# A change to a kernel

A Trainium2 kernel in Tile for eight cores. Each change is traced through the code before it is run; then its result is given, and at the end why.

## The inputs

From the reference program:

~~~python
kernel_name = 'mk_metaformer_d1_conv_nchw256_0f2dba'
_drawn_inputs = setup_float32
def setup_float32(seed: int = 0):
    np.random.seed(seed)
    _w = jnp.asarray
    def _rec_inputs():
        import jax
        import jax.numpy as jnp
        _gk = jax.random.key(0)
        x = -0.0009896 + 1 * jax.random.normal(jax.random.fold_in(_gk, 1), (2, 256, 56, 56), jnp.float32)
        return x
    x = _rec_inputs()
    def _L0_conv_setup():
        import jax, jax.numpy as jnp
        import numpy as np
        K = 7
        NH = 8
        def _window_start(L, k):
            i = jnp.arange(L)
            return jnp.clip(i - k // 2, 0, L - k)
        key = jax.random.key(0)
        ks = jax.random.split(key, 5)
        B, C, H, W = (2, 256, 56, 56)
        return {'x': jax.random.normal(ks[0], (B, C, H, W), dtype=jnp.float32), 'w_qkv': jax.random.normal(ks[1], (3 * C, C), dtype=jnp.float32) * 0.02, 'b_qkv': jnp.zeros((3 * C,), dtype=jnp.float32), 'rpb': jax.random.normal(ks[2], (NH, 2 * K - 1, 2 * K - 1), dtype=jnp.float32) * 0.02, 'w_proj': jax.random.normal(ks[3], (C, C), dtype=jnp.float32) * 0.02, 'b_proj': jnp.zeros((C,), dtype=jnp.float32)}
    _L0_conv_all = _L0_conv_setup()
    _L0_conv_in = {k: v for k, v in _L0_conv_all.items() if k in ('w_qkv', 'b_qkv', 'rpb', 'w_proj', 'b_proj', )}
    del _L0_conv_all
    def _L0_ffn_setup():
        import jax, jax.numpy as jnp
        import numpy as np
        TOP_K = 2
        key = jax.random.key(0)
        ks = jax.random.split(key, 4)
        B, L, D, H, E = (8, 4096, 256, 1024, 8)
        s = 0.02
        return {'x': jax.random.normal(ks[0], (B, L, D), jnp.float32), 'Wg': jax.random.normal(ks[1], (D, E), jnp.float32) * s, 'bg': jnp.zeros((E,), jnp.float32), 'W1': jax.random.normal(ks[2], (E, D, H), jnp.float32) * s, 'b1': jnp.zeros((E, H), jnp.float32), 'W2': jax.random.normal(ks[3], (E, H, D), jnp.float32) * s, 'b2': jnp.zeros((E, D), jnp.float32)}
    _L0_ffn_all = _L0_ffn_setup()
    _L0_ffn_in = {k: v for k, v in _L0_ffn_all.items() if k in ('Wg', 'bg', 'W1', 'b1', 'W2', 'b2', )}
    del _L0_ffn_all
    return {
        "x": x,
        "L0_conv_w_qkv": _L0_conv_in["w_qkv"],
        "L0_conv_b_qkv": _L0_conv_in["b_qkv"],
        "L0_conv_rpb": _L0_conv_in["rpb"],
        "L0_conv_w_proj": _L0_conv_in["w_proj"],
        "L0_conv_b_proj": _L0_conv_in["b_proj"],
        "L0_ffn_Wg": _L0_ffn_in["Wg"],
        "L0_ffn_bg": _L0_ffn_in["bg"],
        "L0_ffn_W1": _L0_ffn_in["W1"],
        "L0_ffn_b1": _L0_ffn_in["b1"],
        "L0_ffn_W2": _L0_ffn_in["W2"],
        "L0_ffn_b2": _L0_ffn_in["b2"],
    }
def setup_float32(seed=0):
    import zlib
    import numpy as np
    out = dict(_drawn_inputs(seed))
    spreads = {'L0_conv_b_qkv': (0.0, 0.1),
     'L0_conv_b_proj': (0.0, 0.1),
     'L0_ffn_bg': (0.0, 0.1),
     'L0_ffn_b1': (0.0, 0.307),
     'L0_ffn_b2': (0.0, 0.1)}
    factors = {'L0_conv_w_qkv': 3.096, 'L0_conv_rpb': 28.237}
    for name, (base, spread) in spreads.items():
        noise = np.random.default_rng([zlib.crc32(name.encode()), seed]).standard_normal(out[name].shape)
        drawn = base * np.exp(spread * noise) if base else spread * noise
        out[name] = jnp.asarray(drawn.astype(out[name].dtype))
    for name, factor in factors.items():
        out[name] = (out[name] * factor).astype(out[name].dtype)
    return out
def setup_inputs():
    return {k: jnp.asarray(v).astype(jnp.bfloat16) for k, v in setup_float32(0).items()}
~~~

## The kernel

This version passes the check below. Parts that the changes do not touch are left out, as marked.

~~~python
import numpy as np
import ml_dtypes
import concourse.bass as bass
from concourse import mybir
from concourse.expressions_rust import smax, smin
F16 = mybir.dt.float16
U16 = mybir.dt.uint16
U32 = mybir.dt.uint32
I32 = mybir.dt.int32
F32 = mybir.dt.float32
BF16 = mybir.dt.bfloat16
ACTF = mybir.ActivationFunctionType
ALU = mybir.AluOpType
AX = mybir.AxisListType
NB = 19
KR, KC = 13, 9
NK = KR * KC
NQ = 21
NEG = -1.0e30
def block_cols():
    res = []
    for j in range(NB):
        q0 = min(3 * j, 53)
        c0 = min(max(3 * j - 3, 0), 47)
# ... lines 25 to 27 left out
PATS = [(0, 0), (3, 0), (51, 47), (53, 47)]
def const_tables():
    mask = np.full((8, 84, 4, NK), NEG, np.float32)
    for c in range(8):
        r0 = min(max(7 * c - 3, 0), 43)
        for pi, (q0, c0) in enumerate(PATS):
            for a in range(7):
                rs = min(max(7 * c + a - 3, 0), 49) - r0
                for b in range(3):
                    cs = min(max(q0 + b - 3, 0), 49) - c0
                    m = np.full((KR, KC), NEG, np.float32)
                    m[rs:rs + 7, cs:cs + 7] = 0.0
# ... lines 40 to 46 stand in the diff
    cf[:, 0:32] = np.tile(np.arange(8), 4)
    cf[56:, 24:32] = -1.0
# ... lines 49 to 65 stand in the diff
    nc = tc.nc
    out = outs[0]
    x = ins["x"]
# ... lines 69 to 84 stand in the diff
    qo = pid * 7 - r0
    why = "pid is in 0..7, so 7 pid - clip(7 pid - 3, 0, 43) is in 0..6"
    qo = nc.s_assert_within(qo, 0, 6, skip_runtime_bounds_check_because=why)
    boff = (6 - qo) * 13
    import contextlib
    with contextlib.ExitStack() as st:
        cp = st.enter_context(tc.tile_pool(name="const", bufs=1))
        big = st.enter_context(tc.tile_pool(name="big", bufs=1))
        wk = st.enter_context(tc.tile_pool(name="work", bufs=2))
        ps = st.enter_context(tc.tile_pool(name="psg", bufs=2, space=bass.MemoryType.PSUM))
        psS = st.enter_context(tc.tile_pool(name="psS", bufs=2, space=bass.MemoryType.PSUM))
# ... lines 96 to 130 stand in the diff
            nc.gpsimd.dma_start(out=exp_d[:, b, :, :], in_=bass.AP(tensor=rpb_d, offset=128 - 80 + b, ap=[[169, 8], [13, 7], [1, NBT]]))
        btab = cp.tile([84, 2, NBT], BF16, name="btab")
        for g in range(2):
            nc.gpsimd.dma_start(out=btab[:, g, :], in_=exp_d[g * 4:(g + 1) * 4].rearrange("h a b t -> (h a b) t"))
        mask = cp.tile([84, 4, NK], BF16, name="mask")
        nc.gpsimd.dma_start(out=mask[:], in_=mask_d[bass.ds(pid, 1), :, :, :].rearrange("o p a k -> (o p) a k"))
        wg = cp.tile([128, 2, 8], BF16, name="wg")
        nc.gpsimd.dma_start(out=wg[:], in_=ins["L0_ffn_Wg"][:, :].rearrange("(t p) e -> p t e", p=128))
        bg = cp.tile([1, 8], BF16, name="bg")
        nc.gpsimd.dma_start(out=bg[:], in_=ins["L0_ffn_bg"][:].rearrange("(o e) -> o e", o=1))
        b2 = cp.tile([8, 256], BF16, name="b2")
        nc.gpsimd.dma_start(out=b2[:], in_=ins["L0_ffn_b2"][:, :])
        w1 = big.tile([128, 8, 2, 1024], BF16, name="w1")
        w2 = big.tile([128, 8, 8, 256], BF16, name="w2")
        ones_m = cp.tile([128, 128], BF16, name="ones_m")
        nc.vector.memset(ones_m[:], 1.0 / 256)
        ones1 = cp.tile([1, 128], BF16, name="ones1")
        nc.vector.memset(ones1[:], 1.0)
        eps6 = cp.tile([128, 1], F32, name="eps6")
# ... lines 150 to 155 stand in the diff
        nc.vector.memset(ones_b[:], 1.0)
        c_zero8 = cp.tile([112, 8], F32, name="c_zero8")
        nc.vector.memset(c_zero8[:], 0.0)
        bpn = cp.tile([1, 256], BF16, name="bpn")
        nc.gpsimd.dma_start(out=bpn[:], in_=ins["L0_conv_b_proj"][:].rearrange("(o e) -> o e", o=1))
        cf = cp.tile([112, CF_N], F32, name="cf")
        nc.gpsimd.dma_start(out=cf[:], in_=cf_d[:, :])
        c_iota8 = cf[:, 0:32].rearrange("p (t e) -> p t e", e=8)
        c_e400 = cf[:, 32:64].rearrange("p (t e) -> p t e", e=8)
# ... lines 165 to 187 stand in the diff
            pt = psT.tile([128, 768], BF16, name="pt", tag="T")
            for t in range(6):
                nc.tensor.transpose(pt[:, t * 128:(t + 1) * 128], wq_n[:, t, ct * 128:(ct + 1) * 128], ident[:])
            nc.vector.tensor_copy(wqT[:, ct, :], pt[:])
        for ct in range(2):
            pt = psT.tile([128, 256], BF16, name="pt", tag="T")
            for t in range(2):
                nc.tensor.transpose(pt[:, t * 128:(t + 1) * 128], wp_n[:, t, ct * 128:(ct + 1) * 128], ident[:])
# ... lines 196 to 202 left out
        def layer_norm(img, ch):
            def src(ct):
# ... lines 205 to 222 left out
            nc.scalar.activation(rs[:], lv[:], ACTF.Exp, scale=-0.5)
            for ct in range(2):
                nc.vector.tensor_tensor(out=xn[:, ct, img, ch * 364:(ch + 1) * 364].rearrange("p (w h) -> p h w", h=13),
                                        in0=xc[:, ct, :].rearrange("p (h w) -> p h w", w=28), in1=rs[:].rearrange("p (h w) -> p h w", w=28), op=ALU.mult)
        xn = big.tile([128, 2, 2, 728], BF16, name="xn", tag="D")
        for img in range(2):
            for ch in range(2):
# ... lines 230 to 237 stand in the diff
        nc.vector.tensor_scalar(bqs[:], biasT[:, 64:66], 32 ** -0.5, None, ALU.mult)
        vblk = big.tile([NK, 2, 17, 256], BF16, name="vblk", tag="A")
        for img in range(2):
            vsb = wk.tile([VT, 7, 256], BF16, name="vsb", tag="B")
            for t in range(7):
                pv = ps.tile([VT, 256], F32, name="pvv", tag="g")
                for ct in range(2):
                    nc.tensor.matmul(pv[:], lhsT=xn[:, ct, img, t * VT:(t + 1) * VT], rhs=wqT[:, ct, 512:768], start=ct == 0, stop=ct == 1)
# ... lines 246 to 252 stand in the diff
                    pk = ps.tile([128, 364], F32, name="pk", tag="g")
                    for ct in range(2):
                        nc.tensor.matmul(pk[:], lhsT=wqT[:, ct, 256 + g * 128:256 + (g + 1) * 128], rhs=xn[:, ct, img, sl], start=ct == 0, stop=ct == 1)
                    nc.vector.tensor_scalar(kT[:, g, img, sl], pk[:], biasT[:, 66 + g:67 + g], None, ALU.add)
                pq = ps.tile([128, 392], F32, name="pq", tag="g")
                for ct in range(2):
                    nc.tensor.matmul(pq[:].rearrange("p (w a) -> p w a", a=7), lhsT=wqT[:, ct, g * 128:(g + 1) * 128], rhs=xn[:, ct, img, :].rearrange("p (w h) -> p w h", h=13)[:, :, bass.ds(qo, 7)], start=ct == 0, stop=ct == 1)
                nc.scalar.activation(qT[:, g, img, :], pq[:], ACTF.Identity, bias=bqs[:, g:g + 1], scale=32 ** -0.5)
                for h in range(4):
                    hp = slice(32 * h, 32 * h + 32)
                    dstv = qbd[hp, g, img, :, h * 21:(h + 1) * 21]
# ... lines 264 to 271 stand in the diff
        bpr = cp.tile([1, 256], BF16, name="bpr")
        pb = ps.tile([1, 256], F32, name="pbr", tag="g")
        for ct in range(2):
            nc.tensor.matmul(pb[:], lhsT=bv16[:, ct:ct + 1], rhs=wpT[:, ct, :], start=ct == 0, stop=False)
        nc.tensor.matmul(pb[:], lhsT=ones1[:, 0:1], rhs=bpn[:], start=False, stop=True)
        nc.vector.tensor_copy(bpr[:], pb[:])
# ... lines 278 to 284 stand in the diff
                po = psO.tile([128, NB, NQ], F32, name="po", tag="o")
                for j0 in range(0, NB, 4):
                    js = list(range(j0, min(j0 + 4, NB)))
                    n = len(js)
                    pS = psS.tile([84, 4, NK], F32, name="pS", tag="S")
                    for i, j in enumerate(js):
                        q0, c0, pat = blocks[j]
                        nc.tensor.matmul(pS[:, i, :], lhsT=flp[:], rhs=bm[:, g, pat, :], start=True, stop=False)
# ... lines 293 to 309 left out
                    for i, j in enumerate(js):
                        jv = min(max(j, 1), 17) - 1
                        for h in range(4):
                            c = g * 128 + h * 32
                            nc.tensor.matmul(po[32 * h:32 * h + 32, j, :], lhsT=vblk[:, img, jv, c:c + 32], rhs=PT[:, i, h * 21:(h + 1) * 21],
                                             start=True, stop=True, tile_position=(0, 32 * h))
# ... lines 316 to 440 stand in the diff
        every = big.tile([128, 2, 8, 784], BF16, name="every", tag="A")
        pys = []
        for ct in range(2):
            py = psO.tile([128, CAP], F32, name="py%d" % ct, tag="o")
# ... lines 445 to 483 stand in the diff
                pf = ps.tile([128, 392], F32, name="pf", tag="g")
                for g in range(2):
                    nc.tensor.matmul(pf[:], lhsT=wpT[:, g, cs], rhs=oT[:, g, img, 0:392], start=g == 0, stop=False)
# ... lines 487 to 493 stand in the diff
                cc.wait_inc(recv, 16, acquire=[every[:, img]])
# ... lines 495 to 497 stand in the diff
~~~

## The check

Each version is built for the chip and then run in the instruction-level simulator with its race detector on. The run must end, and the outputs must be finite and agree with the reference within bounds. A version can fail by a data race, a semaphore race, a deadlock, NaN or inf, wrong values, a read of memory that it has not written, or a refusal by the build. The simulator fills memory that was never written with NaN and refuses most reads of bytes that still belong to an earlier tile. Tile gives a tile its slot at its first write; tiles of one tag take their slots in the order in which the code first writes them, while other ready work may be reordered; a deadlock over slots is found when the kernel is built. The race detector takes semaphore waits and drains, with what follows from them, as order. Queue order serves between TensorE's matmuls and transposes, except in the row-tile case below; on another engine it does not order a compute instruction's write after an earlier compute instruction's read, whatever the distance. It also counts as data races, when nothing orders them, two engines on one PSUM bank and 32-partition quadrant, reads included; two matmuls from different row tiles of one tiling mode into one bank and quadrant; and two Pool instructions in which different Q7 cores both read or both write the same 16 partitions, the cores being counted from each operand's start partition. A wait on an engine's compute instruction covers its earlier compute instructions. Most reads of SBUF or PSUM bytes last written under another tensor's name are refused, padding included.

## Change 1, to the kernel above

~~~diff
--- before.py
+++ after.py
@@ -40,7 +40,8 @@
                     for h in range(4):
                         mask[c, h * 21 + 20 - (b * 7 + a), pi] = m.T.reshape(-1)
     return mask
-CF_N, CH_N = 71, 464
+CF_N, CH_N = 71, 2760
+CB_N = 128 + 84 + 224
 def route_consts():
     p = np.arange(112)
     cf = np.zeros((112, CF_N), np.float32)
@@ -49,17 +50,20 @@
     cf[:, 32:64] = np.tile(np.arange(8) * 400, 4)
     cf[:, 64:71] = 2.0 * (p[:, None] // 16 == np.arange(7)[None])
     ch = np.zeros((112, CH_N), np.float16)
-    ch[:, 0:128] = np.arange(128) % 16
-    ch[:, 128:328] = np.arange(200)
-    ch[:, 328:336] = np.tile(2 * (p[:, None] + 112 * np.arange(4)[None]), (1, 2))
-    ch[56:, 331] = 0
-    ch[56:, 335] = 0
-    ch[:, 336:464] = (p[:, None] % 16 == np.arange(128)[None] % 16)
-    ct = np.zeros((112, 336), np.float32)
-    ct[:, 0:112] = p[:, None] < p[None]
-    ct[:, 112:224] = 1.0
-    ct[:, 224:336] = 1.0
-    return cf, ch, ct
+    ch[:, 0:1024] = np.repeat(np.arange(128) % 16, 8)
+    ch[:, 1024:2624] = np.repeat(np.arange(200) * 16, 8)
+    ch[:, 2624:2632] = np.tile(2 * (p[:, None] + 112 * np.arange(4)[None]), (1, 2))
+    ch[56:, 2627] = 0
+    ch[56:, 2631] = 0
+    ch[:, 2632:2760] = (p[:, None] % 16 == np.arange(128)[None] % 16)
+    cb = np.zeros((128, CB_N), np.float32)
+    cb[:, 0:128] = np.eye(128)
+    for h in range(4):
+        for q in range(21):
+            cb[h * 21 + 20 - q, 128 + h * 21 + q] = 1.0
+    cb[0:112, 212:324] = p[:, None] < p[None]
+    cb[0:112, 324:436] = 1.0
+    return cf, ch, cb
 def input_shard_spec():
     return {}
 def kernel(tc, ins, outs):
@@ -69,16 +73,10 @@
     blocks = block_cols()
     bf = ml_dtypes.bfloat16
     mask_d = nc.inline_tensor(const_tables().astype(bf), name="maskc")
-    ident_d = nc.inline_tensor(np.eye(128).astype(bf), name="identc")
-    flip = np.zeros((84, 84), np.float32)
-    for h in range(4):
-        for q in range(21):
-            flip[h * 21 + 20 - q, h * 21 + q] = 1.0
-    flip_d = nc.inline_tensor(flip.astype(bf), name="flipc")
-    cf_c, ch_c, ct_c = route_consts()
+    cf_c, ch_c, cb_c = route_consts()
     cf_d = nc.inline_tensor(cf_c, name="cfc")
     ch_d = nc.inline_tensor(ch_c, name="chc")
-    ct_d = nc.inline_tensor(ct_c.astype(bf), name="ctc")
+    cb_d = nc.inline_tensor(cb_c.astype(bf), name="cbc")
     rpb_d = nc.dram_tensor("rpbpad", [128 + 1352 + 256], BF16)
     pid = nc.partition_id()
     r0 = smin(smax(pid * 7 - 3, 0), 43)
@@ -96,35 +94,39 @@
         psT = st.enter_context(tc.tile_pool(name="psT", bufs=2, space=bass.MemoryType.PSUM))
         psO = st.enter_context(tc.tile_pool(name="psO", bufs=2, space=bass.MemoryType.PSUM))
         nc.scalar.preload_act_table_set("natural_log_exp_and_others")
-        xw = big.tile([128, 2, 2, 728], BF16, name="xw", tag="C")
-        for img in range(2):
-            for ct in range(2):
-                eng = nc.sync if img == 0 else nc.scalar
-                eng.dma_start(out=xw[:, ct, img, :].rearrange("p (h w) -> p h w", w=56),
-                              in_=x[img, ct * 128:(ct + 1) * 128, bass.ds(r0, KR), :])
-        ident = cp.tile([128, 128], BF16, name="ident")
-        nc.scalar.dma_start(out=ident[:], in_=ident_d[:, :])
-        flp = cp.tile([84, 84], BF16, name="flp")
-        nc.scalar.dma_start(out=flp[:], in_=flip_d[:, :])
-        wq_n = big.tile([128, 6, 256], BF16, name="wq_n", tag="Q")
-        nc.sync.dma_start(out=wq_n[:], in_=ins["L0_conv_w_qkv"][:, :].rearrange("(t p) c -> p t c", p=128))
-        wp_n = big.tile([128, 2, 256], BF16, name="wp_n")
-        nc.scalar.dma_start(out=wp_n[:], in_=ins["L0_conv_w_proj"][:, :].rearrange("(t p) c -> p t c", p=128))
-        bias_n = cp.tile([72, 128], BF16, name="bias_n")
-        nc.scalar.dma_start(out=bias_n[0:64, :], in_=ins["L0_ffn_b1"][:, :].rearrange("e (t p) -> (e t) p", p=128))
-        nc.scalar.dma_start(out=bias_n[64:70, :], in_=ins["L0_conv_b_qkv"][:].rearrange("(t p) -> t p", p=128))
-        nc.scalar.dma_start(out=bias_n[70:72, :], in_=ins["L0_conv_b_proj"][:].rearrange("(t p) -> t p", p=128))
-        xo = big.tile([128, 2, 2, 448], BF16, name="xo")
-        nc.gpsimd.memset(xo[:, :, :, 392:448], 0.0)
-        for img in range(2):
-            for ct in range(2):
-                nc.sync.dma_start(out=xo[:, ct, img, 0:392].rearrange("p (h w) -> p h w", w=56),
-                                  in_=x[img, ct * 128:(ct + 1) * 128, bass.ds(pid * 7, 7), :])
         zpad = cp.tile([1, 256], BF16, name="zpad")
         nc.vector.memset(zpad[:], 0.0)
         nc.gpsimd.dma_start(out=rpb_d[128:128 + 1352].rearrange("(n k) -> n k", k=169), in_=ins["L0_conv_rpb"][:, :, :].rearrange("n a b -> n (a b)"))
-        nc.scalar.dma_start(out=rpb_d[0:128].rearrange("(o k) -> o k", o=1), in_=zpad[:, 0:128])
-        nc.scalar.dma_start(out=rpb_d[1480:1736].rearrange("(o k) -> o k", o=1), in_=zpad[:])
+        nc.gpsimd.dma_start(out=rpb_d[0:128].rearrange("(o k) -> o k", o=1), in_=zpad[:, 0:128])
+        nc.gpsimd.dma_start(out=rpb_d[1480:1736].rearrange("(o k) -> o k", o=1), in_=zpad[:])
+        xw = big.tile([128, 2, 2, 728], BF16, name="xw", tag="C")
+        cb16 = cp.tile([128, CB_N], BF16, name="cb16")
+        wq_n = big.tile([128, 6, 256], BF16, name="wq_n", tag="Q")
+        for img in range(2):
+            for ct in range(2):
+                nc.sync.dma_start(out=xw[:, ct, img, :].rearrange("p (h w) -> p h w", w=56),
+                                  in_=x[img, ct * 128:(ct + 1) * 128, bass.ds(r0, KR), :])
+            if img == 0:
+                nc.sync.dma_start(out=cb16[:], in_=cb_d[:, :])
+                nc.sync.dma_start(out=wq_n[:], in_=ins["L0_conv_w_qkv"][:, :].rearrange("(t p) c -> p t c", p=128))
+        ident = cb16[:, 0:128]
+        flp = cb16[0:84, 128:212]
+        c_tri = cb16[0:112, 212:324]
+        c_val1 = cb16[0:112, 324:436]
+        bias_n = cp.tile([72, 128], BF16, name="bias_n")
+        nc.sync.dma_start(out=bias_n[64:70, :], in_=ins["L0_conv_b_qkv"][:].rearrange("(t p) -> t p", p=128))
+        nc.sync.dma_start(out=bias_n[70:72, :], in_=ins["L0_conv_b_proj"][:].rearrange("(t p) -> t p", p=128))
+        nc.sync.dma_start(out=bias_n[0:64, :], in_=ins["L0_ffn_b1"][:, :].rearrange("e (t p) -> (e t) p", p=128))
+        wp_n = big.tile([128, 2, 256], BF16, name="wp_n")
+        nc.sync.dma_start(out=wp_n[:], in_=ins["L0_conv_w_proj"][:, :].rearrange("(t p) c -> p t c", p=128))
+        xo = big.tile([128, 2, 2, 448], BF16, name="xo")
+        nc.gpsimd.memset(xo[:, :, :, 392:448], 0.0)
+        qbd = big.tile([128, 2, 2, NB, 84], BF16, name="qbd", tag="B")
+        nc.gpsimd.memset(qbd[:].rearrange("p a b c d -> p (a b c d)"), 0.0)
+        for img in range(2):
+            for ct in range(2):
+                nc.sync.dma_start(out=xo[:, ct, img, 0:392].rearrange("p (h w) -> p h w", w=56),
+                                  in_=x[img, ct * 128:(ct + 1) * 128, bass.ds(pid * 7, 7), :])
         NBT = 256
         exp_d = nc.dram_tensor("rpbexp", [8, 3, 7, NBT], BF16)
         for b in range(3):
@@ -150,6 +152,8 @@
         nc.vector.memset(eps6[:], 1e-6)
         mhalf = cp.tile([128, 4], F32, name="mhalf")
         nc.vector.memset(mhalf[:], -0.5)
+        cexp = cp.tile([128, 4], F32, name="cexp")
+        nc.vector.memset(cexp[:], float(np.e))
         ones1w = cp.tile([1, 392], BF16, name="ones1w")
         nc.vector.memset(ones1w[:], 1.0)
         ones_b = cp.tile([128, 128], BF16, name="ones_b")
@@ -165,23 +169,11 @@
         c_j7 = cf[:, 64:71]
         ch = cp.tile([112, CH_N], F16, name="ch")
         nc.gpsimd.dma_start(out=ch[:], in_=ch_d[:, :])
-        c_iota16 = ch[:, 0:128]
-        c_iotaq = ch[:, 128:328]
-        c_tok2 = ch[:, 328:336]
-        c_r16 = ch[:, 336:464]
-        ctri = cp.tile([112, 3 * 112], BF16, name="ctri")
-        nc.gpsimd.dma_start(out=ctri[:], in_=ct_d[:, :])
-        c_tri = ctri[:, 0:112]
-        c_val1 = ctri[:, 112:224]
-        c_valL = ctri[:, 224:336]
+        c_iota16 = ch[:, 0:1024].rearrange("p (m i) -> p m i", i=8)
+        c_iotaq = ch[:, 1024:2624].rearrange("p (m i) -> p m i", i=8)
+        c_tok2 = ch[:, 2624:2632]
+        c_r16 = ch[:, 2632:2760]
         b1g = cp.tile([128, 64], F32, name="b1g")
-        bm = cp.tile([84, 2, 4, NK], BF16, name="bm")
-        for g in range(2):
-            for pi, (q0, c0) in enumerate(PATS):
-                offc = 6 - (q0 - c0)
-                src = btab[:, g, bass.ds(boff + offc, 169)].rearrange("p (i j) -> p i j", j=13)[:, :, 0:9].rearrange("p i j -> p j i")
-                nc.vector.tensor_tensor(out=bm[:, g, pi, :].rearrange("p (j i) -> p j i", j=9), in0=src,
-                                        in1=mask[:, pi, :].rearrange("p (j i) -> p j i", j=9), op=ALU.add)
         wqT = big.tile([128, 2, 768], BF16, name="wqT")
         wpT = big.tile([128, 2, 256], BF16, name="wpT")
         for ct in range(2):
@@ -230,8 +222,6 @@
                 layer_norm(img, ch)
         kT = big.tile([128, 2, 2, 728], BF16, name="kT")
         qT = big.tile([128, 2, 2, 392], BF16, name="qT", tag="Q")
-        qbd = big.tile([128, 2, 2, NB, 84], BF16, name="qbd", tag="B")
-        nc.gpsimd.memset(qbd[:].rearrange("p a b c d -> p (a b c d)"), 0.0)
         vd = nc.dram_tensor("vscr", [2, 728, 256], BF16)
         VT = 104
         bqs = cp.tile([128, 2], F32, name="bqs")
@@ -246,7 +236,7 @@
                 nc.any.tensor_copy(vsb[:, t, :], pv[:])
             nc.sync.dma_start(out=vd[img].rearrange("(t p) c -> p t c", p=VT), in_=vsb[:])
             nc.sync.dma_start(out=vblk[:, img, 0:16, :], in_=bass.AP(tensor=vd, offset=img * 728 * 256, ap=[[256, NK], [39 * 256, 16], [1, 256]]))
-            nc.sync.dma_start(out=vblk[:, img, 16, :], in_=vd[img, 47 * 13:56 * 13, :])
+            vlast = nc.sync.dma_start(out=vblk[:, img, 16, :], in_=vd[img, 47 * 13:56 * 13, :])
             for g in range(2):
                 for ch in range(2):
                     sl = slice(ch * 364, (ch + 1) * 364)
@@ -264,8 +254,16 @@
                     nc.gpsimd.tensor_copy(dstv[:, 0:18], qT[hp, g, img, 0:378].rearrange("p (n q) -> p n q", q=21))
                     nc.gpsimd.tensor_copy(dstv[:, 18], qT[hp, g, img, 371:392])
         for e in range(8):
-            nc.sync.dma_start(out=w1[:, e, :, :], in_=ins["L0_ffn_W1"][e].rearrange("(t p) h -> p t h", p=128))
-            nc.sync.dma_start(out=w2[:, e, :, :], in_=ins["L0_ffn_W2"][e].rearrange("(t p) c -> p t c", p=128))
+            for wd in (nc.sync.dma_start(out=w1[:, e, :, :], in_=ins["L0_ffn_W1"][e].rearrange("(t p) h -> p t h", p=128)),
+                       nc.sync.dma_start(out=w2[:, e, :, :], in_=ins["L0_ffn_W2"][e].rearrange("(t p) c -> p t c", p=128))):
+                tc.add_manual_dep(wd.ins, vlast.ins.name, mybir.DependencyInfo(mybir.DependencyClass.Sync, mybir.DependencyReason.DATA), reason="weights after V")
+        bm = cp.tile([84, 2, 4, NK], BF16, name="bm")
+        for g in range(2):
+            for pi, (q0, c0) in enumerate(PATS):
+                offc = 6 - (q0 - c0)
+                src = btab[:, g, bass.ds(boff + offc, 169)].rearrange("p (i j) -> p i j", j=13)[:, :, 0:9].rearrange("p i j -> p j i")
+                nc.vector.tensor_tensor(out=bm[:, g, pi, :].rearrange("p (j i) -> p j i", j=9), in0=src,
+                                        in1=mask[:, pi, :].rearrange("p (j i) -> p j i", j=9), op=ALU.add)
         LAST_EXP = None
         oT = big.tile([128, 2, 2, 448], BF16, name="oT")
         nc.gpsimd.memset(oT[:, :, :, 392:448], 0.0)
@@ -278,7 +276,145 @@
         TT, NT = 112, 4
         TP = TT * NT
         CAP = 392
-        route = []
+        R, R2 = {}, {}
+        def post(img):
+            stats = wk.tile([TT, NT, 6], F32, name="stats", tag="stats")
+            mv = wk.tile([TT, NT, 2], F32, name="mv", tag="mv")
+            pps = []
+            for t in range(NT):
+                if t % 2 == 0:
+                    pp2 = ps.tile([TT, 2, 256], F32, name="pp", tag="g")
+                pp = pp2[:, t % 2, :]
+                pps.append(pp)
+                ts = slice(t * TT, (t + 1) * TT)
+                for g in range(2):
+                    nc.tensor.matmul(pp, lhsT=oT[:, g, img, ts], rhs=wpT[:, g, :], start=g == 0, stop=False)
+                for ct in range(2):
+                    nc.tensor.matmul(pp[:, ct * 128:(ct + 1) * 128], lhsT=xo[:, ct, img, ts], rhs=ident[:], start=False, stop=False)
+                nc.tensor.matmul(pp, lhsT=ones1[:, 0:TT], rhs=bpr[:], start=False, stop=True)
+                nc.vector.bn_stats(stats[:, t, :], pp)
+                nc.vector.bn_aggr(mv[:, t, :], stats[:, t, :])
+            yield
+            rs2 = wk.tile([TT, NT], F32, name="rs2", tag="rs2")
+            nc.vector.tensor_scalar(rs2[:], mv[:, :, 1], 1e-5, None, ALU.add)
+            nc.gpsimd.tensor_tensor(out=rs2[:], in0=rs2[:], in1=mhalf[0:TT, :], op=ALU.pow)
+            nmr = wk.tile([TT, NT], F32, name="nmr", tag="nmr")
+            nc.vector.scalar_tensor_tensor(out=nmr[:], in0=mv[:, :, 0], scalar=-1.0, in1=rs2[:], op0=ALU.mult, op1=ALU.mult)
+            tk = wk.tile([TT, NT, 256], BF16, name="tk", tag="tk")
+            for t in range(NT):
+                if t % 2:
+                    nc.scalar.activation(tk[:, t, :], pps[t], ACTF.Identity, bias=nmr[:, t:t + 1], scale=rs2[:, t:t + 1])
+                else:
+                    nc.vector.tensor_scalar(tk[:, t, :], pps[t], mv[:, t, 0:1], rs2[:, t:t + 1], ALU.subtract, ALU.mult)
+            yield
+            pT2 = ps.tile([128, 2, TP], BF16, name="pT2", tag="g")
+            for ct in range(2):
+                for t in range(NT):
+                    nc.tensor.transpose(pT2[:, ct, t * TT:(t + 1) * TT], tk[:, t, ct * 128:(ct + 1) * 128], ident[0:TT, 0:TT])
+            tnT = big.tile([128, TP, 2], BF16, name="tnT%d" % img)
+            nc.vector.tensor_copy(tnT[:, :, 0], pT2[:, 0, :])
+            nc.scalar.copy(tnT[:, :, 1], pT2[:, 1, :])
+            yield
+            plg = ps.tile([TT, NT, 8], F32, name="plg", tag="g")
+            for t in range(NT):
+                for ct in range(2):
+                    nc.tensor.matmul(plg[:, t, :], lhsT=tnT[:, t * TT:(t + 1) * TT, ct], rhs=wg[:, ct, :], start=ct == 0, stop=False)
+                nc.tensor.matmul(plg[:, t, :], lhsT=ones1[:, 0:TT], rhs=bg[:], start=False, stop=True)
+            lg = wk.tile([TT, NT, 8], F32, name="lg", tag="lg")
+            nc.vector.tensor_copy(lg[:], plg[:])
+            m8 = wk.tile([TT, NT, 8], F32, name="m8", tag="m8")
+            i8 = wk.tile([TT, NT, 8], U32, name="i8", tag="i8")
+            for t in range(NT):
+                nc.vector.max_with_indices(m8[:, t, :], i8[:, t, :], lg[:, t, :])
+            oh = wk.tile([TT, 2, NT, 8], F32, name="oh", tag="oh")
+            for k in range(2):
+                nc.vector.tensor_tensor(out=oh[:, k], in0=c_iota8[:], in1=i8[:, :, k:k + 1].to_broadcast([TT, NT, 8]), op=ALU.is_equal)
+            ohs = wk.tile([TT, NT, 8], BF16, name="ohs", tag="ohs")
+            nc.vector.tensor_tensor(out=ohs[:], in0=oh[:, 0], in1=oh[:, 1], op=ALU.add)
+            yield
+            prk = ps.tile([TT, NT, 8], F32, name="prk", tag="g")
+            nc.tensor.matmul(prk[:], lhsT=c_tri[:], rhs=ohs[:], start=True, stop=False)
+            for t in range(NT - 1):
+                n = NT - 1 - t
+                nc.tensor.matmul(prk[:, t + 1:, :], lhsT=c_val1[:], rhs=ohs[:, t:t + 1, :].to_broadcast([TT, n, 8]), start=False, stop=t == NT - 2)
+            pcn = ps.tile([TT, 8], F32, name="pcn", tag="g")
+            for t in range(NT):
+                nc.tensor.matmul(pcn[:], lhsT=c_val1[:], rhs=ohs[:, t, :], start=t == 0, stop=t == NT - 1)
+            yield
+            cnt = wk.tile([TT, 8], F32, name="cnt", tag="cnt")
+            nc.vector.tensor_copy(cnt[:], pcn[:])
+            cum = wk.tile([TT, 8], F32, name="cum", tag="cum")
+            nc.vector.tensor_tensor_scan(cum[:], cnt[:], c_zero8[:], 0.0, ALU.add, ALU.add)
+            cb = wk.tile([TT, 8], F32, name="cb", tag="cb")
+            nc.vector.tensor_tensor(out=cb[:], in0=cum[:], in1=cnt[:], op=ALU.subtract)
+            ri = big.tile([1, 2, 8], I32, name="ri%d" % img)
+            nc.vector.tensor_scalar(ri[:, 0, :], cnt[0:1, :], 1.0, None, ALU.max)
+            nc.vector.tensor_copy(ri[:, 1, :], cb[0:1, :])
+            pz = wk.tile([TT, 2, NT, 8], F32, name="pz", tag="pz")
+            nc.vector.tensor_tensor(out=pz[:, 0], in0=prk[:], in1=c_e400[:], op=ALU.add)
+            nc.vector.tensor_tensor(out=pz[:, 1], in0=prk[:], in1=cb[:].unsqueeze(1).to_broadcast([TT, NT, 8]), op=ALU.add)
+            pos = wk.tile([TT, 2, 2, NT], F32, name="pos", tag="pos")
+            for kind in range(2):
+                pr = wk.tile([TT, 2, NT, 8], F32, name="pr", tag="pr")
+                nc.vector.tensor_tensor(out=pr[:], in0=oh[:], in1=pz[:, kind].unsqueeze(1).to_broadcast([TT, 2, NT, 8]), op=ALU.mult)
+                nc.vector.tensor_reduce(out=pos[:, kind].rearrange("p k t -> p (k t)"), in_=pr[:].rearrange("p k t e -> p (k t) e"), axis=AX.X, op=ALU.add)
+            p32 = pos[:, 0].rearrange("p k t -> p (k t)")
+            pi = wk.tile([TT, 2 * NT], I32, name="pi", tag="pi")
+            nc.vector.tensor_copy(pi[:], p32)
+            qr = wk.tile([TT, 2, 2 * NT], I32, name="qr", tag="qr")
+            nc.vector.tensor_scalar(qr[:, 0], pi[:], 15, None, ALU.bitwise_and)
+            nc.vector.tensor_scalar(qr[:, 1], pi[:], 0xFFF0, None, ALU.bitwise_and)
+            qh2 = wk.tile([TT, 2, 2 * NT], F16, name="qh2", tag="qh2")
+            nc.vector.tensor_copy(qh2[:], qr[:])
+            rh, qh = qh2[:, 0], qh2[:, 1]
+            A = wk.tile([TT, 128, 2 * NT], F16, name="A", tag="A")
+            nc.vector.tensor_tensor(out=A[:], in0=c_iota16, in1=rh.unsqueeze(1).to_broadcast([TT, 128, 2 * NT]), op=ALU.is_equal)
+            nc.vector.tensor_tensor(out=A[:], in0=A[:], in1=c_tok2.unsqueeze(1).to_broadcast([TT, 128, 2 * NT]), op=ALU.mult)
+            B = wk.tile([TT, 200, 2 * NT], F16, name="B", tag="B")
+            nc.vector.tensor_tensor(out=B[:], in0=c_iotaq, in1=qh.unsqueeze(1).to_broadcast([TT, 200, 2 * NT]), op=ALU.is_equal)
+            yield
+            pix = ps.tile([128, 200], F32, name="pix", tag="g")
+            for i in range(2 * NT):
+                nc.tensor.matmul(pix[:], lhsT=A[:, :, i], rhs=B[:, :, i], start=i == 0, stop=i == 2 * NT - 1)
+            ixD = big.tile([128, 200], U16, name="ixD%d" % img)
+            nc.vector.tensor_copy(ixD[:], pix[:])
+            R[img] = (tnT, ri, ixD)
+            yield
+            C = wk.tile([TT, 2 * NT, 7], F16, name="C", tag="C")
+            nc.vector.tensor_tensor(out=C[:], in0=pos[:, 1].rearrange("p k t -> p (k t)").unsqueeze(2).to_broadcast([TT, 2 * NT, 7]),
+                                    in1=c_j7[:].unsqueeze(1).to_broadcast([TT, 2 * NT, 7]), op=ALU.mult)
+            pic = ps.tile([128, 56], F32, name="pic", tag="g")
+            nc.tensor.matmul(pic[:], lhsT=c_r16[:], rhs=C[:].rearrange("p a b -> p (a b)"), start=True, stop=True)
+            ixC = big.tile([128, 56], U16, name="ixC%d" % img)
+            nc.vector.tensor_copy(ixC[:], pic[:])
+            dd = wk.tile([TT, NT], F32, name="dd", tag="dd")
+            nc.vector.tensor_tensor(out=dd[:], in0=m8[:, :, 1], in1=m8[:, :, 0], op=ALU.subtract)
+            th = wk.tile([TT, NT], F32, name="th", tag="th")
+            nc.gpsimd.tensor_tensor(out=th[:], in0=cexp[0:TT, :], in1=dd[:], op=ALU.pow)
+            nc.vector.tensor_scalar(th[:], th[:], 1.0, None, ALU.add)
+            w12 = wk.tile([TT, 2, NT], F32, name="w12", tag="w12")
+            nc.vector.reciprocal(w12[:, 0, :], th[:])
+            nc.vector.tensor_scalar(w12[:, 1, :], w12[:, 0, :], -1.0, 1.0, ALU.mult, ALU.add)
+            yield
+            wb = big.tile([128, 2, TP], BF16, name="wb%d" % img)
+            for k in range(2):
+                pwb = ps.tile([128, TP], F32, name="pwb", tag="g")
+                for t in range(NT):
+                    dg = wk.tile([TT, TT], BF16, name="dg", tag="dg")
+                    nc.vector.tensor_scalar(dg[:], ident[0:TT, 0:TT], w12[:, k, t:t + 1], None, ALU.mult)
+                    nc.tensor.matmul(pwb[:, t * TT:(t + 1) * TT], lhsT=ones_b[0:TT, :], rhs=dg[:], start=True, stop=True)
+                nc.vector.tensor_copy(wb[:, k, :], pwb[:])
+                yield
+            wd2 = wk.tile([TT, 2, NT, 8], F32, name="wd2", tag="pr")
+            nc.vector.tensor_tensor(out=wd2[:], in0=oh[:], in1=w12[:].unsqueeze(3).to_broadcast([TT, 2, NT, 8]), op=ALU.mult)
+            wdd = wk.tile([TT, NT, 8], BF16, name="wdd", tag="wdd")
+            nc.vector.tensor_tensor(out=wdd[:], in0=wd2[:, 0], in1=wd2[:, 1], op=ALU.add)
+            pwt = ps.tile([8, TP], BF16, name="pwt", tag="g")
+            for t in range(NT):
+                nc.tensor.transpose(pwt[:, t * TT:(t + 1) * TT], wdd[:, t, :], ident[0:TT, 0:TT])
+            wdT = big.tile([8, TP], BF16, name="wdT%d" % img)
+            nc.vector.tensor_copy(wdT[:], pwt[:])
+            R2[img] = (ixC, wb, wdT)
         for img in range(2):
             vp = []
             for g in range(2):
@@ -316,125 +452,9 @@
                 o4 = oT[:, g, img, 0:392].rearrange("p (a w) -> p a w", w=56)
                 nc.vector.tensor_copy(o4[:, :, 0:54].rearrange("p a (n b) -> p n a b", b=3), po[:, 0:18, :].rearrange("p n (b a) -> p n a b", b=3))
                 nc.vector.tensor_copy(o4[:, :, 53:56], po[:, 18, :].rearrange("p (b a) -> p a b", b=3))
-            stats = wk.tile([TT, NT, 6], F32, name="stats", tag="stats")
-            mv = wk.tile([TT, NT, 2], F32, name="mv", tag="mv")
-            pps = []
-            for t in range(NT):
-                if t % 2 == 0:
-                    pp2 = ps.tile([TT, 2, 256], F32, name="pp", tag="g")
-                pp = pp2[:, t % 2, :]
-                pps.append(pp)
-                ts = slice(t * TT, (t + 1) * TT)
-                for g in range(2):
-                    nc.tensor.matmul(pp, lhsT=oT[:, g, img, ts], rhs=wpT[:, g, :], start=g == 0, stop=False)
-                for ct in range(2):
-                    nc.tensor.matmul(pp[:, ct * 128:(ct + 1) * 128], lhsT=xo[:, ct, img, ts], rhs=ident[:], start=False, stop=False)
-                nc.tensor.matmul(pp, lhsT=ones1[:, 0:TT], rhs=bpr[:], start=False, stop=True)
-                nc.vector.bn_stats(stats[:, t, :], pp)
-                nc.vector.bn_aggr(mv[:, t, :], stats[:, t, :])
-            ve = wk.tile([TT, NT], F32, name="ve", tag="ve")
-            nc.vector.tensor_scalar(ve[:], mv[:, :, 1], 1e-5, None, ALU.add)
-            rs2 = wk.tile([TT, NT], F32, name="rs2", tag="rs2")
-            nc.gpsimd.tensor_tensor(out=rs2[:], in0=ve[:], in1=mhalf[0:TT, :], op=ALU.pow)
-            tk = wk.tile([TT, NT, 256], BF16, name="tk", tag="tk")
-            for t in range(NT):
-                nc.vector.tensor_scalar(tk[:, t, :], pps[t], mv[:, t, 0:1], rs2[:, t:t + 1], ALU.subtract, ALU.mult)
-            pT2 = psT.tile([128, 2, TP], BF16, name="pT2", tag="T")
-            for ct in range(2):
-                for t in range(NT):
-                    nc.tensor.transpose(pT2[:, ct, t * TT:(t + 1) * TT], tk[:, t, ct * 128:(ct + 1) * 128], ident[0:TT, 0:TT])
-            tnT = big.tile([128, TP, 2], BF16, name="tnT%d" % img)
-            nc.vector.tensor_copy(tnT[:].rearrange("p t c -> p c t"), pT2[:])
-            plg = ps.tile([TT, NT, 8], F32, name="plg", tag="g")
-            for t in range(NT):
-                for ct in range(2):
-                    nc.tensor.matmul(plg[:, t, :], lhsT=tnT[:, t * TT:(t + 1) * TT, ct], rhs=wg[:, ct, :], start=ct == 0, stop=False)
-                nc.tensor.matmul(plg[:, t, :], lhsT=ones1[:, 0:TT], rhs=bg[:], start=False, stop=True)
-            lg = wk.tile([TT, NT, 8], F32, name="lg", tag="lg")
-            nc.vector.tensor_copy(lg[:], plg[:])
-            m8 = wk.tile([TT, NT, 8], F32, name="m8", tag="m8")
-            i8 = wk.tile([TT, NT, 8], U32, name="i8", tag="i8")
-            for t in range(NT):
-                nc.vector.max_with_indices(m8[:, t, :], i8[:, t, :], lg[:, t, :])
-            dd = wk.tile([TT, NT], F32, name="dd", tag="dd")
-            nc.vector.tensor_tensor(out=dd[:], in0=m8[:, :, 1], in1=m8[:, :, 0], op=ALU.subtract)
-            th = wk.tile([TT, NT], F32, name="th", tag="th")
-            nc.scalar.activation(th[:], dd[:], ACTF.Exp)
-            nc.vector.tensor_scalar(th[:], th[:], 1.0, None, ALU.add)
-            w12 = wk.tile([TT, 2, NT], F32, name="w12", tag="w12")
-            nc.vector.reciprocal(w12[:, 0, :], th[:])
-            nc.vector.tensor_scalar(w12[:, 1, :], w12[:, 0, :], -1.0, 1.0, ALU.mult, ALU.add)
-            oh = wk.tile([TT, 2, NT, 8], F32, name="oh", tag="oh")
-            for k in range(2):
-                nc.vector.tensor_tensor(out=oh[:, k], in0=c_iota8[:], in1=i8[:, :, k:k + 1].to_broadcast([TT, NT, 8]), op=ALU.is_equal)
-            ohs = wk.tile([TT, NT, 8], BF16, name="ohs", tag="ohs")
-            nc.vector.tensor_tensor(out=ohs[:], in0=oh[:, 0], in1=oh[:, 1], op=ALU.add)
-            prk = ps.tile([TT, NT, 8], F32, name="prk", tag="g")
-            nc.tensor.matmul(prk[:], lhsT=c_tri[:], rhs=ohs[:], start=True, stop=False)
-            for t in range(NT - 1):
-                n = NT - 1 - t
-                nc.tensor.matmul(prk[:, t + 1:, :], lhsT=c_val1[:], rhs=ohs[:, t:t + 1, :].to_broadcast([TT, n, 8]), start=False, stop=t == NT - 2)
-            pcn = ps.tile([TT, 8], F32, name="pcn", tag="g")
-            for t in range(NT):
-                nc.tensor.matmul(pcn[:], lhsT=c_val1[:] if t < NT - 1 else c_valL[:], rhs=ohs[:, t, :], start=t == 0, stop=t == NT - 1)
-            cnt = wk.tile([TT, 8], F32, name="cnt", tag="cnt")
-            nc.vector.tensor_copy(cnt[:], pcn[:])
-            cum = wk.tile([TT, 8], F32, name="cum", tag="cum")
-            nc.vector.tensor_tensor_scan(cum[:], cnt[:], c_zero8[:], 0.0, ALU.add, ALU.add)
-            cb = wk.tile([TT, 8], F32, name="cb", tag="cb")
-            nc.vector.tensor_tensor(out=cb[:], in0=cum[:], in1=cnt[:], op=ALU.subtract)
-            ri = big.tile([1, 2, 8], I32, name="ri%d" % img)
-            nc.vector.tensor_scalar(ri[:, 0, :], cnt[0:1, :], 1.0, None, ALU.max)
-            nc.vector.tensor_copy(ri[:, 1, :], cb[0:1, :])
-            pz = wk.tile([TT, 2, NT, 8], F32, name="pz", tag="pz")
-            nc.vector.tensor_tensor(out=pz[:, 0], in0=prk[:], in1=c_e400[:], op=ALU.add)
-            nc.vector.tensor_tensor(out=pz[:, 1], in0=prk[:], in1=cb[:].unsqueeze(1).to_broadcast([TT, NT, 8]), op=ALU.add)
-            pos = wk.tile([TT, 2, 2, NT], F32, name="pos", tag="pos")
-            for kind in range(2):
-                pr = wk.tile([TT, 2, NT, 8], F32, name="pr", tag="pr")
-                nc.vector.tensor_tensor(out=pr[:], in0=oh[:], in1=pz[:, kind].unsqueeze(1).to_broadcast([TT, 2, NT, 8]), op=ALU.mult)
-                nc.vector.tensor_reduce(out=pos[:, kind].rearrange("p k t -> p (k t)"), in_=pr[:].rearrange("p k t e -> p (k t) e"), axis=AX.X, op=ALU.add)
-            pi = wk.tile([TT, 2, NT], I32, name="pi", tag="pi")
-            nc.vector.tensor_copy(pi[:], pos[:, 0])
-            qi = wk.tile([TT, 2 * NT], I32, name="qi", tag="qi")
-            nc.vector.tensor_scalar(qi[:], pi[:].rearrange("p k t -> p (k t)"), 4, None, ALU.logical_shift_right)
-            rr = wk.tile([TT, 2 * NT], I32, name="rr", tag="rr")
-            nc.vector.tensor_scalar(rr[:], pi[:].rearrange("p k t -> p (k t)"), 15, None, ALU.bitwise_and)
-            A = wk.tile([TT, 2 * NT, 128], F16, name="A", tag="A")
-            nc.vector.tensor_tensor(out=A[:], in0=c_iota16[:].unsqueeze(1).to_broadcast([TT, 2 * NT, 128]), in1=rr[:].unsqueeze(2).to_broadcast([TT, 2 * NT, 128]), op=ALU.is_equal)
-            nc.vector.tensor_tensor(out=A[:], in0=A[:], in1=c_tok2[:].unsqueeze(2).to_broadcast([TT, 2 * NT, 128]), op=ALU.mult)
-            B = wk.tile([TT, 2 * NT, 200], F16, name="B", tag="B")
-            nc.vector.tensor_tensor(out=B[:], in0=c_iotaq[:].unsqueeze(1).to_broadcast([TT, 2 * NT, 200]), in1=qi[:].unsqueeze(2).to_broadcast([TT, 2 * NT, 200]), op=ALU.is_equal)
-            pix = ps.tile([128, 200], F32, name="pix", tag="g")
-            for i in range(2 * NT):
-                nc.tensor.matmul(pix[:], lhsT=A[:, i, :], rhs=B[:, i, :], start=i == 0, stop=i == 2 * NT - 1)
-            ixD = big.tile([128, 200], U16, name="ixD%d" % img)
-            nc.vector.tensor_copy(ixD[:], pix[:])
-            C = wk.tile([TT, 2 * NT, 7], F16, name="C", tag="C")
-            nc.vector.tensor_tensor(out=C[:], in0=pos[:, 1].rearrange("p k t -> p (k t)").unsqueeze(2).to_broadcast([TT, 2 * NT, 7]),
-                                    in1=c_j7[:].unsqueeze(1).to_broadcast([TT, 2 * NT, 7]), op=ALU.mult)
-            pic = ps.tile([128, 56], F32, name="pic", tag="g")
-            nc.tensor.matmul(pic[:], lhsT=c_r16[:], rhs=C[:].rearrange("p a b -> p (a b)"), start=True, stop=True)
-            ixC = big.tile([128, 56], U16, name="ixC%d" % img)
-            nc.vector.tensor_copy(ixC[:], pic[:])
-            wb = big.tile([128, 2, TP], BF16, name="wb%d" % img)
-            for k in range(2):
-                pwb = ps.tile([128, TP], F32, name="pwb", tag="g")
-                for t in range(NT):
-                    dg = wk.tile([TT, TT], BF16, name="dg", tag="dg")
-                    nc.vector.tensor_scalar(dg[:], ident[0:TT, 0:TT], w12[:, k, t:t + 1], None, ALU.mult)
-                    nc.tensor.matmul(pwb[:, t * TT:(t + 1) * TT], lhsT=ones_b[0:TT, :], rhs=dg[:], start=True, stop=True)
-                nc.vector.tensor_copy(wb[:, k, :], pwb[:])
-            wd2 = wk.tile([TT, 2, NT, 8], F32, name="wd2", tag="pr")
-            nc.vector.tensor_tensor(out=wd2[:], in0=oh[:], in1=w12[:].unsqueeze(3).to_broadcast([TT, 2, NT, 8]), op=ALU.mult)
-            wdd = wk.tile([TT, NT, 8], BF16, name="wdd", tag="wdd")
-            nc.vector.tensor_tensor(out=wdd[:], in0=wd2[:, 0], in1=wd2[:, 1], op=ALU.add)
-            pwt = psT.tile([8, TP], BF16, name="pwt", tag="T")
-            for t in range(NT):
-                nc.tensor.transpose(pwt[:, t * TT:(t + 1) * TT], wdd[:, t, :], ident[0:TT, 0:TT])
-            wdT = big.tile([8, TP], BF16, name="wdT%d" % img)
-            nc.vector.tensor_copy(wdT[:], pwt[:])
-            route.append((tnT, ri, ixD, ixC, wb, wdT))
+            if img == 0:
+                for _ in post(0):
+                    pass
         b1c = nc.scalar.copy(b1g[:], biasT[:, 0:64])
         tc.add_manual_dep(b1c.ins, LAST_EXP.ins.name, mybir.DependencyInfo(mybir.DependencyClass.NoSync, mybir.DependencyReason.DATA), reason="gelu table after exp")
         mine = big.tile([128, 2, 2, 392], BF16, name="mine", tag="D")
@@ -445,39 +465,47 @@
             nc.vector.memset(py[:], 0.0)
             pys.append(py)
         hTs = big.tile([128, 2, 8, CAP], BF16, name="hTs", tag="B")
-        for img in range(2):
-            tnT, ri, ixD, ixC, wb, wdT = route[img]
-            yc = big.tile([128, 784 + CAP, 2], BF16, name="yc", tag="C")
+        ET = mybir.EngineType
+        units = [(img, e) for img in range(2) for e in range(8)]
+        XG, REG, YC, CBV = {}, {}, {}, {}
+        def gather(u):
+            img, e = units[u]
+            tnT, ri, ixD = R[img]
+            xg = wk.tile([128, CAP, 2], BF16, name="xg", tag="xg", bufs=3)
+            nc.gpsimd.indirect_copy(xg[:], tnT[:, 0:392, :], ixD[:, e * 25:(e + 1) * 25], True)
+            XG[u] = xg
+        def load_regs(img):
+            ri = R[img][1]
             for e in range(8):
                 npe = nc.tensor.value_load(ri[0:1, 0, e:e + 1], min_val=1, max_val=CAP)
-                nact = nc.scalar.value_load(ri[0:1, 0, e:e + 1], min_val=1, max_val=CAP)
-                cbv = nc.vector.value_load(ri[0:1, 1, e:e + 1], min_val=0, max_val=784)
                 rp = nc.tensor.shape_register(2 * e)
                 rp2 = nc.tensor.shape_register(2 * e + 1)
                 nc.tensor.move_shape([rp, rp2], [[(1, npe)], [(2, npe)]])
+                nact = nc.scalar.value_load(ri[0:1, 0, e:e + 1], min_val=1, max_val=CAP)
                 ra = nc.scalar.shape_register(e)
                 nc.scalar.move_shape([ra], [[(1, nact)]])
-                xg = wk.tile([128, CAP, 2], BF16, name="xg", tag="xg", bufs=3)
-                nc.gpsimd.indirect_copy(xg[:], tnT[:, 0:392, :], ixD[:, e * 25:(e + 1) * 25], True)
-                hT = hTs[:, e % 2]
-                for ht in range(8):
-                    ph = psS.tile([128, CAP], F32, name="ph", tag="S")
-                    for ct in range(2):
-                        nc.tensor.matmul(ph[:].shape_from_register(rp), lhsT=w1[:, e, ct, ht * 128:(ht + 1) * 128],
-                                         rhs=xg[:, :, ct].shape_from_register(rp2), start=ct == 0, stop=ct == 1)
-                    nc.scalar.activation(hT[:, ht, :].shape_from_register(ra), ph[:].shape_from_register(ra), ACTF.Gelu, bias=b1g[:, e * 8 + ht:e * 8 + ht + 1])
-                for ct in range(2):
-                    py = pys[ct]
-                    for ht in range(8):
-                        nc.tensor.matmul(py[:].shape_from_register(rp), lhsT=w2[:, e, ht, ct * 128:(ct + 1) * 128],
-                                         rhs=hT[:, ht, :].shape_from_register(rp), start=ht == 0, stop=ht == 7)
-                    nc.vector.tensor_copy(yc[:, bass.ds(cbv, CAP), ct], py[:])
+                REG[img, e] = (rp, rp2, ra)
+        def mm2(u, k):
+            img, e = units[u]
+            rp = REG[img, e][0]
+            ct, ht = k // 8, k % 8
+            nc.tensor.matmul(pys[ct][:].shape_from_register(rp), lhsT=w2[:, e, ht, ct * 128:(ct + 1) * 128],
+                             rhs=hTs[:, u % 2, ht, :].shape_from_register(rp), start=ht == 0, stop=ht == 7)
+            if ht == 7:
+                if ct == 0:
+                    CBV[u] = nc.vector.value_load(R[img][1][0:1, 1, e:e + 1], min_val=0, max_val=784)
+                nc.vector.tensor_copy(YC[img][:, bass.ds(CBV[u], CAP), ct], pys[ct][:])
+        def fin(img):
+            ixC, wb, wdT = R2[img]
+            yc = YC[img]
             gt = wk.tile([128, 2, 392, 2], BF16, name="gt", tag="B")
             for k in range(2):
                 nc.gpsimd.indirect_copy(gt[:, k], yc[:, 0:784, :], ixC[:, k * 28:k * 28 + 25], True)
+            yield
             pr2 = wk.tile([128, 2, 392, 2], BF16, name="pr2", tag="B")
             for k in range(2):
                 nc.vector.tensor_tensor(out=pr2[:, k], in0=gt[:, k], in1=wb[:, k, 0:392].unsqueeze(2).to_broadcast([128, 392, 2]), op=ALU.mult)
+                yield
             nc.vector.tensor_tensor(out=pr2[:, 0], in0=pr2[:, 0], in1=pr2[:, 1], op=ALU.add)
             for ct in range(2):
                 cs = slice(ct * 128, (ct + 1) * 128)
@@ -487,7 +515,9 @@
                 nc.tensor.matmul(pf[:], lhsT=ident[:], rhs=xo[:, ct, img, 0:392], start=False, stop=False)
                 nc.tensor.matmul(pf[:], lhsT=bpr[:, cs], rhs=ones1w[:, 0:392], start=False, stop=False)
                 nc.tensor.matmul(pf[:], lhsT=b2[:, cs], rhs=wdT[:, 0:392], start=False, stop=True)
+                yield
                 nc.vector.tensor_tensor(out=mine[:, img, ct, :], in0=pf[:], in1=pr2[:, 0, :, ct], op=ALU.add)
+        def send(img):
             with tc.collective(replica_groups=[list(range(8))], shared_outs=[every[:, img]], sems=1) as cc:
                 (recv,) = cc.sems
                 cc.remote_dma_broadcast_einops(every[:, img], mine[:, img].rearrange("p b c -> p (b c)"), remote_sem=recv, repeat="R p f -> S p R f")
@@ -495,3 +525,43 @@
             ev = every[:, img].rearrange("p r (t k) -> p r t k", t=2)
             for ct in range(2):
                 nc.sync.dma_start(out=out[img, ct * 128:(ct + 1) * 128].rearrange("c (r h) w -> c r (h w)", r=8), in_=ev[:, :, ct, :])
+        with tc.manual_schedule(engines={ET.PE, ET.DVE, ET.Activation, ET.Pool}):
+            gen = post(1)
+            load_regs(0)
+            for img in range(2):
+                YC[img] = None
+            for u, (img, e) in enumerate(units):
+                if e == 0:
+                    YC[img] = big.tile([128, 784 + CAP, 2], BF16, name="yc%d" % img)
+                if u == 0:
+                    gather(0)
+                    gather(1)
+                if u + 2 < 16 and units[u + 2][0] == img:
+                    gather(u + 2)
+                rp, rp2, ra = REG[img, e]
+                xg = XG[u]
+                for ht in range(8):
+                    ph = (psS if ht % 2 else psT).tile([128, CAP], F32, name="ph", tag="S" if ht % 2 else "T")
+                    for ct in range(2):
+                        nc.tensor.matmul(ph[:].shape_from_register(rp), lhsT=w1[:, e, ct, ht * 128:(ht + 1) * 128],
+                                         rhs=xg[:, :, ct].shape_from_register(rp2), start=ct == 0, stop=ct == 1)
+                    nc.scalar.activation(hTs[:, u % 2, ht, :].shape_from_register(ra), ph[:].shape_from_register(ra), ACTF.Gelu, bias=b1g[:, e * 8 + ht:e * 8 + ht + 1])
+                    if u:
+                        mm2(u - 1, 2 * ht)
+                        mm2(u - 1, 2 * ht + 1)
+                    if ht % 3 == 2:
+                        next(gen, None)
+                if u == 7:
+                    for _ in gen:
+                        pass
+                    gather(8)
+                    gather(9)
+                    load_regs(1)
+                if u == 8:
+                    gen = fin(0)
+            for k in range(16):
+                mm2(15, k)
+            for _ in fin(1):
+                pass
+        for img in range(2):
+            send(img)
~~~

### Trace

1. The diff, in order.
   - Constants: `ch` grows to 2760 columns, pre-expanded by 8. `ident`, `flp`, `c_tri` and `c_val1` become slices of `cb16`; `c_valL` goes.
   - Loads move to the sync queue, the pads to gpsimd. The `qbd` memset moves up, `bm` moves down, `cexp` is new.
   - Weight DMAs get a Sync dependency on `vlast`.
   - The routing code becomes the generator `post(img)`. Its PSUM tiles all take tag "g", its A/B layout is transposed, and Exp becomes a Pool pow.
   - The expert loop becomes `units` under `manual_schedule`, with `load_regs`, `gather`, `mm2` one unit late, `fin`, and `send` at the end. `yc` gets its own slot per image.

2. Do the constants still mean the same? `qh` is `pi & 0xFFF0`, up to 3184 in steps of 16, and `c_iotaq` is 16q. Multiples of 16 up to 3184 are exact in fp16. `np.repeat(...,8)` viewed as `(m i)` gives value m at every i, which matches `A[:, m, i]`. `c_tok2` tiles four token bases twice, matching i = 4k + t. The old `ct` filled both 112:224 and 224:336 with 1.0, so using `c_val1` for the last t changes nothing.

3. Does each slice of `cb16` get its bytes? `cb_d` is [128, 436] and one DMA writes all of it. `ident` is 0:128, `flp` is 84 rows of 128:212, `c_tri` is 212:324, `c_val1` is 324:436. All read partitions start at 0. Closed by `nc.sync.dma_start(out=cb16[:], in_=cb_d[:, :])`.

4. Are the new operands legal? The Pool pow ops read `mv`-derived `rs2`, `cexp` and `dd`, all SBUF. The Trainium skill's PSUM page bars GpSimd from PSUM, and none of these lies there. `cexp` is filled by `memset`, and e ** dd equals exp(dd). `nmr` = -mean * rstd used as a bias on ScalarE equals the VectorE form (x - mean) * rstd.

5. Can the two "g" slots starve `post`? `pp2` takes both slots (t = 0, 2). `pT2` needs the first back, and its last readers are the `tk` writes of t = 0, 1, issued before the transposes. `plg`, `prk`, `pcn` follow: `prk` and `pcn` live together, and `pix` takes a slot after the `pz` reads of `prk`. [128,2,448] bf16 is 1792 B and [112,2,256] fp32 is 2048 B, one bank each. The VectorE and ScalarE reads of one bank (`pT2`, `pps`) lie within one tile, and Tile serialises such same-bank pairs. No cycle.

6. Do `gather` and the `xg` slots lock up? With bufs=3, units 0, 1, 2 are gathered at u = 0. At u = 1, `gather(3)` needs unit 0's slot, whose matmuls are already issued. At u = 6 and 7, u + 2 belongs to image 1 and is skipped; units 8 and 9 are gathered after `post(1)` is drained, so `R[1]` exists. Every wait points to earlier code.

7. Does `fin(0)` see a complete `yc0`? It becomes `gen` after unit 8, when all 16 `mm2(7, k)` are issued. Two `next` calls per unit (ht = 2, 5) over units 9 to 15 make 14, against 5 yields. Complete in time. `fin(1)` follows `mm2(15, ·)`.

8. SBUF space. `yc0`/`yc1` add 9408 B and `ch` adds 4592 B. The hidden work tiles of `layer_norm` and the softmax are left out, so the total cannot be formed and nothing rests on it.

9. Shape registers. `load_regs(img)` runs `rp = nc.tensor.shape_register(2 * e)` and `move_shape([rp, rp2], [[(1, npe)], [(2, npe)]])`, with an index that depends on e only. So image 0 and image 1 share registers 0..15 on TensorE and 0..7 on ScalarE. The before-version set each one directly before its expert's matmuls, and image 1 reloaded it only after image 0's use. When is each one last used now?
   - u = 0: first-layer matmuls use `REG[0,0]`; `mm2(0, k)` is issued during u = 1 with `REG[0,0][0]`, register 0. Unchanged by then.
   - u = 6: `mm2(5, k)` uses register 10, still image 0's count.
   - u = 7: first-layer matmuls use registers 14 and 15, and `mm2(6, k)` uses 12. Then `if u == 7:` drains `gen`, gathers, and calls `load_regs(1)`, which moves image 1's counts into all of 0..15, register 14 included.
   - u = 8: `if u: mm2(u - 1, 2 * ht)` issues `mm2(7, 0..15)`. It takes `rp = REG[0, 7][0]`, which is shape register 14, now holding image 1's expert 7 count.

10. Does anything restore it? `REG[img, e] = (rp, rp2, ra)` keeps only the handle. No second `move_shape` with image 0's `npe` appears between `load_regs(1)` and `mm2(7, ·)`. TensorE is among the engines in `manual_schedule`, where the code order is the intended order. ScalarE is safe: unit 7's Gelu calls were issued before the reload.

11. What follows numerically? Let n0 and n1 be expert 7's counts in images 0 and 1 on one core; total slots are 784, about 98 each on average.
   - n1 < n0, say 90 against 100: `py` columns 90..99 are not written for unit 7 and keep expert 6's leftover (or older) sums. `tensor_copy(YC[0][:, bass.ds(cbv, CAP), ct], pys[ct][:])` places those ten columns as expert 7's output, and `fin(0)` gathers them for real tokens. The result is finite and wrong.
   - n1 > n0: columns n0..n1-1 read `hTs[:, 1, ht]` beyond what unit 7 wrote. Expert 7 is the last, so the products land at `yc` index 784 or later and `fin` reads only 0:784. Where n1 exceeds the counts of units 1, 3, 5 and 7 together, those bytes still belong to `qbd` (tag "B") and the read would be refused; that depends on the data.
   Eight cores with different rows make n1 = n0 on all of them implausible, and n1 < n0 on some core nearly sure.

12. The tail. `send` follows the schedule; `mine` is written by `fin`. The same register question for image 1: `mm2(15, ·)` uses image 1's own counts. Only unit 7 is hit.

13. Weighing. The deciding fault is `load_regs(1)` overwriting register 14 before `mm2(7, ·)` uses it. It is fixed by the issue order. Wrong tokens of image 0 for expert 7 are the likely form; a refused read of `hTs` is possible if expert 7 is the largest of the odd experts; a loose tolerance might hide a few dozen tokens. The forecast is wrong values.

Verdict before the run: it gives wrong values (chance of passing: 12 in 100).

### Result

The version passed the check.

## Why change 1 passed

A near version was refused by the build:

~~~text
AssertionError: tensor_scalar on nc.gpsimd: op0=add and op1=pow must each be one of bypass, add, subtract, mult, max, min, is_equal, is_gt, is_ge, is_le, is_lt, the Pool engine's TENSOR_SCALAR op set (neuron-cc: NCC_IXCG966 "Instruction engine check failed (Pool)"; a bit-vector op pair is a Vector-engine-only form there, NCC_IBIR766). not_equal and the bit-vector ops run on nc.vector.tensor_scalar; divide, pow, mod and abs_max on neither engine's tensor_scalar
~~~

From that version to this one:

~~~diff
--- before.py
+++ after.py
@@ -151,4 +151,6 @@
         eps6 = cp.tile([128, 1], F32, name="eps6")
         nc.vector.memset(eps6[:], 1e-6)
+        mhalf = cp.tile([128, 4], F32, name="mhalf")
+        nc.vector.memset(mhalf[:], -0.5)
         cexp = cp.tile([128, 4], F32, name="cexp")
         nc.vector.memset(cexp[:], float(np.e))
@@ -295,5 +297,6 @@
             yield
             rs2 = wk.tile([TT, NT], F32, name="rs2", tag="rs2")
-            nc.gpsimd.tensor_scalar(rs2[:], mv[:, :, 1], 1e-5, -0.5, ALU.add, ALU.pow)
+            nc.vector.tensor_scalar(rs2[:], mv[:, :, 1], 1e-5, None, ALU.add)
+            nc.gpsimd.tensor_tensor(out=rs2[:], in0=rs2[:], in1=mhalf[0:TT, :], op=ALU.pow)
             nmr = wk.tile([TT, NT], F32, name="nmr", tag="nmr")
             nc.vector.scalar_tensor_tensor(out=nmr[:], in0=mv[:, :, 0], scalar=-1.0, in1=rs2[:], op0=ALU.mult, op1=ALU.mult)
@@ -357,15 +360,17 @@
                 nc.vector.tensor_reduce(out=pos[:, kind].rearrange("p k t -> p (k t)"), in_=pr[:].rearrange("p k t e -> p (k t) e"), axis=AX.X, op=ALU.add)
             p32 = pos[:, 0].rearrange("p k t -> p (k t)")
-            rf = wk.tile([TT, 2 * NT], F32, name="rf", tag="rf")
-            nc.vector.tensor_scalar(rf[:], p32, 16.0, None, ALU.mod)
-            qh = wk.tile([TT, 2 * NT], F16, name="qh", tag="qh")
-            nc.vector.tensor_tensor(out=qh[:], in0=p32, in1=rf[:], op=ALU.subtract)
-            rh = wk.tile([TT, 2 * NT], F16, name="rh", tag="rh")
-            nc.vector.tensor_copy(rh[:], rf[:])
+            pi = wk.tile([TT, 2 * NT], I32, name="pi", tag="pi")
+            nc.vector.tensor_copy(pi[:], p32)
+            qr = wk.tile([TT, 2, 2 * NT], I32, name="qr", tag="qr")
+            nc.vector.tensor_scalar(qr[:, 0], pi[:], 15, None, ALU.bitwise_and)
+            nc.vector.tensor_scalar(qr[:, 1], pi[:], 0xFFF0, None, ALU.bitwise_and)
+            qh2 = wk.tile([TT, 2, 2 * NT], F16, name="qh2", tag="qh2")
+            nc.vector.tensor_copy(qh2[:], qr[:])
+            rh, qh = qh2[:, 0], qh2[:, 1]
             A = wk.tile([TT, 128, 2 * NT], F16, name="A", tag="A")
-            nc.vector.tensor_tensor(out=A[:], in0=c_iota16, in1=rh[:].unsqueeze(1).to_broadcast([TT, 128, 2 * NT]), op=ALU.is_equal)
+            nc.vector.tensor_tensor(out=A[:], in0=c_iota16, in1=rh.unsqueeze(1).to_broadcast([TT, 128, 2 * NT]), op=ALU.is_equal)
             nc.vector.tensor_tensor(out=A[:], in0=A[:], in1=c_tok2.unsqueeze(1).to_broadcast([TT, 128, 2 * NT]), op=ALU.mult)
             B = wk.tile([TT, 200, 2 * NT], F16, name="B", tag="B")
-            nc.vector.tensor_tensor(out=B[:], in0=c_iotaq, in1=qh[:].unsqueeze(1).to_broadcast([TT, 200, 2 * NT]), op=ALU.is_equal)
+            nc.vector.tensor_tensor(out=B[:], in0=c_iotaq, in1=qh.unsqueeze(1).to_broadcast([TT, 200, 2 * NT]), op=ALU.is_equal)
             yield
             pix = ps.tile([128, 200], F32, name="pix", tag="g")
~~~

The risk the near version exposes is the new arithmetic in `post`. Its build stopped at `nc.gpsimd.tensor_scalar(rs2[:], mv[:, :, 1], 1e-5, -0.5, ALU.add, ALU.pow)`. The message gives the deciding rule: pow is outside Pool's tensor_scalar set, and "divide, pow, mod and abs_max on neither engine's tensor_scalar". Here the add is `nc.vector.tensor_scalar(..., 1e-5, None, ALU.add)`, and pow is a Pool `tensor_tensor` against `mhalf`, the form the earlier kernel already used. `cexp` follows it too.

The near version also had `ALU.mod` in a Vector tensor_scalar; by the same message it would likely have been refused next (not run). Here `bitwise_and` with 15 and with 0xFFF0, on Vector over I32, replaces it. Positions reach at most 2800 + 391 = 3191, so the masked part is at most 3184, a multiple of 16 and exact in fp16; `c_iotaq` holds `np.arange(200) * 16`, so the equality still matches.

The place most open to wrong values is the register reload named in step 9. No printed line closes it: `load_regs(1)` precedes `mm2(7, ·)`. The pass shows only that the outputs stayed within bounds and that no read was refused. Whether the count differences were tolerated or the handle behaves otherwise is not shown.

On a chip. No chip run of this version is shown, and a pass in the simulator leaves that open.

The trace in hindsight. Steps 11 and 13 went wrong. Step 9's order is as printed, but step 11 turned a stale count into a failed check by assuming n1 < n0 does visible damage. It bounded neither how many tokens are hit nor how large the error is: only the last n0 − n1 columns of one expert in image 0, each expert result then scaled by its weight in `wb` and added to the attention and residual terms. Step 13 named tolerance as a way out and still gave 12. The check says "within bounds", which called for that estimate.

Step 11 also says the refused read needs n1 above the counts of units 1, 3, 5 and 7 "together"; it is their largest, since they share one `hTs` half.

Step 4 tested the new operations for memory and arithmetic only, not for the engine's op set, the rule that refused the near version. The earlier kernel's `nc.gpsimd.tensor_tensor(..., op=ALU.pow)` would have shown the accepted form. The passing version still has step 9's order.

To carry over. When arithmetic moves between engines, check each op against that engine's set for that instruction form, as pow is refused in tensor_scalar but accepted in Pool tensor_tensor. When a reused shape register is reloaded before a deferred matmul, estimate the affected columns and error size before forecasting wrong values.
